# A change to a kernel

A Trainium2 kernel in raw Bass. Each change is traced through the code before it is run; then its result is given, and at the end why.

## The inputs

The reference program's inputs, by name, type and shape:

~~~text
L0_attn_x: float32 [2, 1024, 128]
L0_attn_w_dw: float32 [128, 3]
L0_attn_w_pw: float32 [128, 128]
L0_attn_w_qkv: float32 [384, 128]
L0_attn_w_o: float32 [128, 128]
L0_attn_w_gate: float32 [128, 128]
L0_attn_b_gate: float32 [128]
L0_attn_ln_g: float32 [128]
L0_attn_ln_b: float32 [128]
L0_attn_w_moe_gate: float32 [4, 128]
L0_attn_w1: float32 [4, 512, 128]
L0_attn_b1: float32 [4, 512]
L0_attn_w2: float32 [4, 128, 512]
L0_attn_b2: float32 [4, 128]
L0_ffn_wg: float32 [128, 8]
L0_ffn_w_gate: float32 [8, 128, 512]
L0_ffn_w_down: float32 [8, 512, 128]
L0_c: float32 [2, 128]
L0_wmod: float32 [128, 768]
~~~

## The kernel

This version passes the check below. Parts that the changes do not touch are left out, as marked.

~~~python
from contextlib import ExitStack
import concourse.bass as bass
from concourse import mybir
F32 = mybir.dt.float32
F32R = mybir.dt.float32r
BF16 = mybir.dt.bfloat16
U32 = mybir.dt.uint32
ALU = mybir.AluOpType
ACT = mybir.ActivationFunctionType
AX = mybir.AxisListType
P = 128
BATCH, SEQ, D = 2, 1024, 128
TOKENS = BATCH * SEQ
TILES = TOKENS // P
BT = 4
NBLK = TILES // BT
# ... lines 17 to 19 left out
GROUPS = ((0, 4), (4, 4), (8, 4), (12, 2), (14, 2))
NG = len(GROUPS)
# ... lines 22 to 41 left out
def block_kernel(nc, x, small, proj, wmod, w1, w2, b2, w_up, w_down, const, cmask, out):
    with ExitStack() as ctx:
        def sb(name, shape, dt=F32):
            return ctx.enter_context(nc.sbuf_tensor(name, shape, dt))
        def sem(name):
            return ctx.enter_context(nc.semaphore(name))
# ... lines 48 to 50 left out
        B_D, B_Q, B_KV, B_M, B_UP, B_DN = 0, 1, 2, 4, (5, 6), 7
# ... lines 52 to 66 left out
        x_sb = sb("x_sb", [P, TILES, D])
        x2 = sb("x2", [P, TILES, D])
        h3r = sb("h3r", [P, TILES, ROW])
# ... lines 70 to 87 left out
        rden = sb("rden", [P, 2, HEADS])
        att = sb("att", [P, 2, D])
        attT = sb("attT", [P, W])
        gate = wmod_sb[:, 0:W]
        x2T = attT
        h2T = sb("h2T", [P, W])
        h2h, h2l = sb("h2h", [P, 2, W], F32R), sb("h2l", [P, 2, W], F32R)
        hid = sb("hid", [P, 2, FC, W])
        acc = sb("acc", [P, BT, D])
        gwT = sb("gwT", [P, P])
        gwp = sb("gwp", [P, 2, P])
        h3T = sb("h3T", [P, W])
        st = sb("st", [P, BT, 6])
        mv = [sb(f"mv{i}", [P, TILES, 2]) for i in range(3)]
        ve = [sb(f"ve{i}", [P, TILES]) for i in range(3)]
        rstd = [sb(f"rstd{i}", [P, TILES]) for i in range(3)]
        shift = [sb(f"shift{i}", [P, TILES]) for i in range(2)]
        mhalf = sb("mhalf", [P, BT])
        zero = wuh[:, 0:2, :].bitcast(F32).rearrange("p e f -> p (e f)")
        scT = sb("scT", [P, 2])
        scb = sb("scb", [P, 2, P])
        modT = sb("modT", [P, 2, 2])
        hbg = sb("hbg", [P, 1])
        modb = sb("modb", [P, BATCH, 4, D])
        gtmp = sb("gtmp", [P, 2, BATCH, D])
        sm = sb("sm", [P, BT, 4])
        sm_r = sb("sm_r", [P, 2, BT])
        lg = sb("lg", [P, BT, E2])
        top = sb("top", [P, BT, E2])
        topi = sb("topi", [P, BT, E2], U32)
        ex = sb("ex", [P, 2, BT])
        gt_ = sb("gt_", [P, BT])
        rt = sb("rt", [P, 4, BT, E2])
        ohb = sb("ohb", [P, TILES, 2 * E2], BF16)
        before = sb("before", [P, NG, 2 * E2], BF16)
        chose = sb("chose", [P, 2 * E2])
        exps = sb("exps", [P, TILES, 2])
        loc = sb("loc", [P, 3, BT])
        dest = sb("dest", [P, TILES, 2])
        past = sb("past", [P, 2, BT])
        dest_i = sb("dest_i", [P, TILES, 2], U32)
        count = sb("count", [P, E2])
        addr = sb("addr", [P, 4, BT])
        back_i = sb("back_i", [P, E2, BT], U32)
        back = wide[:, 0:TILES * 2 * D].rearrange("p (k t d) -> p k t d", t=TILES, k=2)
        second, trash, in_first, row_w = (
            acc[:, 0, i * E2 * BT:(i + 1) * E2 * BT].rearrange("p (e t) -> p e t", e=E2) for i in range(4))
        def gate_rows(e):
            return (conv if e % 2 == 0 else diff)[:].rearrange("p (t d) -> p t d", t=BT)
        def rows(e):
            return phi[:, e % 2].rearrange("p t d -> p (t d)")[:, 0:BT * ROW].rearrange("p (t d) -> p t d", t=BT)
        L = lambda n: [sem(f"{n}_{i}") for i in range(NBLK)]
        x_in = L("x_in")
        small_in, mod_in, proj_in, w2_in, wd_in = (sem(n) for n in ("small_in", "mod_in", "proj_in", "w2_in", "wd_in"))
        wst_in = [sem(f"wst_in_{i}") for i in range(3)]
        w_high, w_split = sem("w_high"), sem("w_split")
        zero_ready, zeroed = sem("zero_ready"), sem("zeroed")
        sc_ready, scb_ready, mod_ps, mod_ready = (sem(n) for n in ("sc_ready", "scb_ready", "mod_ps", "mod_ready"))
        pads_ready, v_ones = sem("pads_ready"), sem("v_ones")
        modb_ready, rot0_ready, exp0_ready, phi0_ready = (
            sem(n) for n in ("modb_ready", "rot0_ready", "exp0_ready", "phi0_ready"))
        dve_step, pool_step = sem("dve_step"), sem("pool_step")
        var_ready = [sem(f"var{i}_ready") for i in range(3)]
        rstd_ready = [sem(f"rstd{i}_ready") for i in range(3)]
        xh_ready, hT_ps, hT_ready, taps_ready, conv0_ready, conv_ready, pw_ps, x1_ready, diff_ready = (
            sem(n) for n in ("xh_ready", "hT_ps", "hT_ready", "taps_ready", "conv0_ready", "conv_ready", "pw_ps", "x1_ready",
                             "diff_ready"))
        qkv_ps, qkv_ready, rot_parts, rot_ready, exp_ready, phi_ready = (
            sem(n) for n in ("qkv_ps", "qkv_ready", "rot_parts", "rot_ready", "exp_ready", "phi_ready"))
        kv_ready, cum_ps, tail_ps, qT_ps, qT_ready, cum_read, tail_read, state_ready, att_ready, attT_ps, attT_ready = (
            sem(n) for n in ("kv_ready", "cum_ps", "tail_ps", "qT_ps", "qT_ready", "cum_read", "tail_read",
                             "state_ready", "att_ready", "attT_ps", "attT_ready"))
        og_ps, gate_ready, x2T_ready, x2_ps, x2_ready, xm_ready, h2T_ps, h2T_ready, h2_split = (
            sem(n) for n in ("og_ps", "gate_ready", "x2T_ready", "x2_ps", "x2_ready", "xm_ready", "h2T_ps",
                             "h2T_ready", "h2_split"))
        mix_ps, mix_shift, mix_exp, mix_ready, gwT_ps, gwT_ready, b2_ps, acc_ready, x3_ready, h2_high = (
            sem(n) for n in ("mix_ps", "mix_shift", "mix_exp", "mix_ready", "gwT_ps", "gwT_ready", "b2_ps",
                             "acc_ready", "x3_ready", "h2_high"))
        up_ps, hid_ready, down_ps, down_added, last_ps, last_added = (
            sem(n) for n in ("up_ps", "hid_ready", "down_ps", "down_added", "last_ps", "last_added"))
        h3_ready, h3T_ps, h3T_ready, route_ps, route_shift, route_exp, onehot_ready, before_ready, pos_ps, dest_ready = (
            sem(n) for n in ("h3_ready", "h3T_ps", "h3T_ready", "route_ps", "route_shift", "route_exp",
                             "onehot_ready", "before_ready", "pos_ps", "dest_ready"))
        firsts_in = sem("firsts_in")
        seconds_in = [sem(f"seconds_in_{q}") for q in range(NG)]
        rows_in = [sem(f"rows_in_{e}") for e in range(E2)]
        rowsT_ps, rowsT_hi, rowsT_lo, eup_ps, ehid_ready, edown_ps, eout_ready, back_i_ready = (
            sem(n) for n in ("rowsT_ps", "rowsT_hi", "rowsT_lo", "eup_ps", "ehid_ready", "edown_ps", "eout_ready",
                             "back_i_ready"))
        chosen_written = [sem(f"chosen_written_{i}") for i in range(2)]
        back_in = [L(f"back_in{k}") for k in range(2)]
        comb_ready, stored = sem("comb_ready"), sem("stored")
        LAG = BT + 3
        STEPS = NBLK * E1 + LAG
        LAST = NBLK - 1
        HALF_BANKS = ((7, 2), (3, 4))
        LAST_BANKS = (6, 7, 0, 1)
        def live(blk):
            return 0 <= blk < NBLK
        def qkv_bank(t):
            blk, j = divmod(t, BT)
            return ((B_Q, B_KV, B_KV + 1, B_M), (B_Q, B_UP[0], B_UP[1], B_Q))[min(blk, 1)][j] if blk < 3 else B_Q
        def pw_bank(blk):
            return B_DN if 1 <= blk <= 2 else B_D
        def route_bank(q):
            return B_D if q < LAST - 1 else B_Q
        def mix_bank(e):
            return B_DN
        def cols(ap, blk, pad):
            o = pad + (blk % BPB) * W
            return ap[:, blk // BPB, o:o + W]
        def wait_phi(engine, t):
            if t == 0:
                engine.wait_ge(phi0_ready, 1)
            else:
                engine.wait_ge(phi_ready, t // BT + 1)
        def up_weights(k):
            return (wuh, wul) if k // E1 == 1 else (w1h, w1l)
        def tiles(ap, blk):
            return ap[:, blk * BT:(blk + 1) * BT]
        def group(ap, g):
            t, n = GROUPS[g]
            return ap[:, t:t + n]
        def hidden(e, c):
            if e < NBLK * E1 - 2:
                return hid[:, e % 2, c, :]
            if e == NBLK * E1 - 2:
                return kv[:].rearrange("p i n -> p (i n)")[:, c * W:(c + 1) * W]
            half = (rot_b, qk)[c // 2]
            return half[:].rearrange("p t d -> p (t d)")[:, c % 2 * W:(c % 2 + 1) * W]
        def xstage(e):
            return (xh if e % 2 == 0 else xm)[:]
        def gelus(act, e):
            for c in range(FC):
                u = e * FC + c
                act.wait_ge(eup_ps, u + 1)
                if e >= 2 and c == 0:
                    act.wait_ge(edown_ps, 2 * (e - 1))
                if e < 2 and c == 0:
                    act.wait_ge(last_ps, 4)
                nc.scalar.activation(hid[:, e % 2, c, :], ps[:, 2 + c, :], ACT.Gelu).then_inc(ehid_ready, 1)
        def load_back(engine, k):
            for half in chosen_written:
                engine.wait_ge(half, 16 * BT * E2 // 2)
            cv = chosen[0:2 * TOKENS, :].rearrange("(k b p t) d -> p k b (t d)", k=2, b=NBLK, p=P)
            for b in range(NBLK):
                engine.dma_start(tiles(back[:, k], b).rearrange("p t d -> p (t d)"), cv[:, k, b]) \
                    .then_inc(back_in[k][b], 16)
        block = ctx.enter_context(nc.Block())
        @block.sync
        def _(sp):
            xv = x.rearrange("b (t p) d -> p (b t) d", p=P)
            ov = out.rearrange("b (t p) d -> p (b t) d", p=P)
            sp.dma_start(tiles(x_sb, 0), tiles(xv, 0)).then_inc(x_in[0], 16)
            sp.dma_start(s_sb[:], small).then_inc(small_in, 16)
            sp.dma_start(c_sb[:], const).then_inc(small_in, 16)
            sp.dma_start(cm_sb[:], cmask).then_inc(small_in, 16)
            sp.dma_start(wmod_sb[:], wmod).then_inc(mod_in, 16)
            sp.dma_start(tiles(x_sb, 1), tiles(xv, 1)).then_inc(x_in[1], 16)
            sp.dma_start(proj_sb[:], proj).then_inc(proj_in, 16)
            sp.dma_start(wst[:], w1).then_inc(wst_in[0], 16)
            for b in range(2, NBLK):
                sp.dma_start(tiles(x_sb, b), tiles(xv, b)).then_inc(x_in[b], 16)
            sp.dma_start(w2_sb[:], w2).then_inc(w2_in, 16)
            sp.dma_start(b2_sb[:], b2).then_inc(w2_in, 16)
            sp.dma_start(wd_sb[:], w_down).then_inc(wd_in, 16)
            sp.wait_ge(zero_ready, 1)
            for e in range(E2):
                sp.dma_start(line[e * CAP:(e + 1) * CAP, :].rearrange("(p r) d -> p (r d)", p=P),
                             zero[:, 0:BT * ROW]).then_inc(zeroed, 16)
            cz = chosen[0:2 * TOKENS, :].rearrange("(p r) d -> p (r d)", p=P)
            for i in range(BT):
                sp.dma_start(cz[:, i * 1024:(i + 1) * 1024], zero).then_inc(zeroed, 16)
            for half in range(2):
                sp.wait_ge(w_split, E1 * (half + 1))
                sp.dma_start(wst[:], w_up[:, half * E1:(half + 1) * E1, :]).then_inc(wst_in[1 + half], 16)
            sp.wait_ge(firsts_in, 16 * TILES)
            for q in range(NG):
                sp.wait_ge(seconds_in[q], 16 * GROUPS[q][1])
            for e in range(E2):
                if e >= 2:
                    sp.wait_ge(rowsT_ps, e - 1)
                    sp.wait_ge(back_i_ready, e - 1)
                sp.dma_start(rows(e).rearrange("p t d -> p (t d)"), line[e * CAP:(e + 1) * CAP, :].rearrange("(p t) d -> p (t d)", p=P)) \
                    .then_inc(rows_in[e], 16)
            load_back(sp, 0)
            for b in range(NBLK):
                sp.wait_ge(comb_ready, b + 1)
                sp.dma_start(tiles(ov, b), tiles(x_sb, b)).then_inc(stored, 16)
            sp.wait_ge(stored, 16 * NBLK)
        @block.gpsimd
        def _(pool):
            g = nc.gpsimd
            n = [0]
            def step(ins):
                n[0] += 1
                ins.then_inc(pool_step, 1)
                return n[0]
            g.memset(zero, 0.0).then_inc(zero_ready, 1)
            a = step(g.memset(mhalf[:], -0.5))
            g.memset(gwp[:], 0.0)
            g.memset(before[:, 0, :], 0.0)
            for par in range(2):
                for j in range(BT):
                    last = g.memset(vx[:, par, j, DH * HEADS:NH9], 1.0)
            last.then_inc(v_ones, 1)
            pool.wait_ge(pool_step, a)
            def inv_std3(q):
                pool.wait_ge(var_ready[2], q + 1)
                pool.wait_ge(pool_step, step(g.tensor_scalar(group(ve[2], q), group(mv[2], q)[:, :, 1], LN_EPS, None,
                                                             ALU.add)))
                g.tensor_tensor(group(rstd[2], q), group(ve[2], q), mhalf[:, 0:GROUPS[q][1]], ALU.pow) \
                    .then_inc(rstd_ready[2], 1)
            def inv_std(i, blk):
                pool.wait_ge(var_ready[i], blk + 1)
                a = step(g.tensor_scalar(tiles(ve[i], blk), tiles(mv[i], blk)[:, :, 1], LN_EPS, None, ALU.add))
                a = step(g.tensor_scalar(tiles(shift[i], blk), tiles(mv[i], blk)[:, :, 0], -1.0, None, ALU.mult))
                pool.wait_ge(pool_step, a)
                ins = g.tensor_tensor(tiles(rstd[i], blk), tiles(ve[i], blk), mhalf[:], ALU.pow)
                pool.wait_ge(pool_step, step(ins))
                g.tensor_tensor(tiles(shift[i], blk), tiles(shift[i], blk), tiles(rstd[i], blk), ALU.mult) \
                    .then_inc(rstd_ready[i], 1)
            def split(k):
                hi, lo = (w[:, k % E1, :] for w in up_weights(k))
                pool.wait_ge(w_high, k + 1)
                g.tensor_tensor(lo, wst[:, k % E1, :], hi.bitcast(F32), ALU.subtract).then_inc(w_split, 1)
            def difference(blk):
                pool.wait_ge(x1_ready, blk + 1)
                if blk >= 1:
                    pool.wait_ge(og_ps, blk)
                g.tensor_tensor(diff[:], cols(x1T, blk, 1), cols(x1T, blk, 0), ALU.subtract) \
                    .then_inc(diff_ready, 1)
            def residual3(blk):
                pool.wait_ge(down_added, (blk + 1) * E1)
                ga = modb[:, blk // BPB, 0, None, :].broadcast_to([P, BT, D])
                pool.wait_ge(pool_step, step(g.tensor_tensor(acc[:], acc[:], ga, ALU.mult)))
                g.tensor_tensor(tiles(x_sb, blk), acc[:], tiles(x_sb, blk), ALU.add).then_inc(x3_ready, 1)
            def rotate_sum(blk):
                pool.wait_ge(rot_parts, blk)
                a = phi[:, blk % 2]
                g.tensor_tensor(a, a, rot_b[:], ALU.add).then_inc(rot_ready, 1)
            def scatter(k, t, done):
                g.indirect_dma_start(out=line,
                                     out_offset=bass.IndirectOffsetOnAxis(dest_i[:, t, k:k + 1], 0),
                                     in_=h3r[:, t, :], in_offset=None).then_inc(done, 16)
            def scatters(q, which=(1, 0), j0=0, j1=BT):
                t0, n = GROUPS[q]
                pool.wait_ge(dest_ready, q + 1)
                for k in which:
                    if k == 0 and q >= 1 and j0 == 0:
                        pool.wait_ge(seconds_in[q - 1], 16 * GROUPS[q - 1][1])
                    for t in range(t0 + j0, t0 + min(n, j1)):
                        scatter(k, t, firsts_in if k == 0 else seconds_in[q])
            inv_std(0, 0)
            inv_std(0, 1)
            for s in range(STEPS):
                b, f = divmod(s, BT)
                if f == 3 and b >= 2 and live(b + 1):
                    rotate_sum(b + 1)
                if f == 2 and live(b - 1):
                    inv_std(1, b - 1)
                if f == 2 and b < 2:
                    rotate_sum(b + 1)
                if f == 0 and live(b - 3):
                    residual3(b - 3)
                if f == 1 and live(b - 3):
                    inv_std3(b - 3)
                if f == 1 and b - 4 == 1:
                    scatters(1, (1,))
                if f == 2 and live(b + 2):
                    inv_std(0, b + 2)
                if f == 3 and live(b):
                    difference(b)
                if s < 2 * E1:
                    split(s)
                if f == 2 and b - 4 == 0:
                    scatters(0)
                if f == 2 and b - 4 == 1:
                    scatters(1, (0,))
            scatters(LAST - 1, (1,), 0, 3)
            inv_std3(LAST)
            scatters(LAST - 1, (1,), 3, 4)
            scatters(LAST - 1, (0,), 0, 2)
            inv_std3(LAST + 1)
            scatters(LAST - 1, (0,), 2, 4)
            scatters(LAST)
            scatters(LAST + 1)
            for e in range(E1):
                split(2 * E1 + e)
            for e in range(E2):
                for j in range(BT):
                    pool.wait_ge(eout_ready, BT * e + j + 1)
                    g.indirect_dma_start(out=chosen, out_offset=bass.IndirectOffsetOnAxis(back_i[:, e, j:j + 1], 0),
                                         in_=xstage(e)[:, j, :], in_offset=None).then_inc(chosen_written[e % 2], 16)
        @block.scalar
        def _(act):
            a_ = nc.scalar
            act.wait_ge(small_in, 48)
            a_.activation(scT[:], s_sb[:, S_C:S_C + 2], ACT.Silu).then_inc(sc_ready, 1)
            def normalise(i, blk, src, dst, done):
                act.wait_ge(rstd_ready[i], blk + 1)
                for j in range(BT):
                    t = BT * blk + j
                    last = a_.activation(dst[:, j, :], src[:, t, :], ACT.Identity, bias=shift[i][:, t:t + 1],
                                         scale=rstd[i][:, t:t + 1])
                last.then_inc(done, 1)
            def modulation_rows():
                act.wait_ge(mod_ps, 2)
                for b in range(BATCH):
                    last = a_.activation(modb[:, b].rearrange("p m d -> p (m d)"), ps[:, B_UP[b], :], ACT.Copy)
                last.then_inc(modb_ready, 1)
            def high_part(k):
                act.wait_ge(wst_in[k // E1], 16)
                if k == E1:
                    act.wait_ge(zeroed, 16 * (E2 + BT))
                if k == 2 * E1:
                    act.wait_ge(up_ps, NBLK * E1 * FC)
                a_.activation(up_weights(k)[0][:, k % E1, :], wst[:, k % E1, :], ACT.Copy).then_inc(w_high, 1)
            def xhat(blk):
                if blk >= 1:
                    act.wait_ge(hT_ps, blk)
                normalise(0, blk, x_sb, xh, xh_ready)
            def xhat2(blk):
                if blk >= 1:
                    act.wait_ge(h2T_ps, blk)
                normalise(1, blk, x2, xm, xm_ready)
            def hT_evac(blk):
                b = blk // BPB
                act.wait_ge(hT_ps, blk + 1)
                if blk == 0:
                    act.wait_ge(mod_ready, 1)
                    act.wait_ge(pads_ready, 1)
                a_.activation(cols(hT, blk, 2), ps[:, B_D, :], ACT.Identity, bias=modT[:, 0, b:b + 1],
                              scale=modT[:, 1, b:b + 1]).then_inc(hT_ready, 1)
                if blk == LAST:
                    act.wait_ge(hT_ready, blk + 1)
# ... lines 424 to 489 left out
            def silu(u):
# ... lines 491 to 494 left out
                if e == NBLK * E1 - 2:
                    act.wait_ge(tail_ps, TILES)
# ... lines 497 to 501 left out
            def h3T_evac(q):
                n = GROUPS[q][1] * P
# ... lines 504 to 507 left out
            def route_exps(q):
                n = GROUPS[q][1]
# ... lines 510 to 527 left out
            for s in range(STEPS):
# ... lines 529 to 534 left out
                def query(s):
                    if s < TILES:
                        qT_evac(s)
                def attended(s):
                    if 1 <= s <= TILES:
# ... lines 540 to 600 left out
            for q in range(LAST, NG):
# ... lines 602 to 613 left out
        def _(dve):
# ... lines 615 to 835 left out
            def residual3(q):
                t, n = GROUPS[q]
# ... lines 838 to 842 left out
            def stats3(q):
                n = GROUPS[q][1]
# ... lines 845 to 852 left out
            def norm3(q):
                t0, n = GROUPS[q]
# ... lines 855 to 866 left out
            def route_a(q):
                n = GROUPS[q][1]
# ... lines 869 to 892 left out
                if q < NG - 1:
                    v.tensor_tensor(before[:, q + 1, :], before[:, q, :], chose[:], ALU.add).then_inc(before_ready, 1)
            def route_b(q):
                n = GROUPS[q][1]
                tail = group(h3r, q)
                v.tensor_copy(tail[:, :, D], group(c_sb[:, C_TOK:C_TOK + TILES], q))
# ... lines 899 to 903 left out
            def route_c(q):
                n = GROUPS[q][1]
# ... lines 906 to 911 left out
                if q == NG - 1:
# ... lines 913 to 953 left out
            for s in range(STEPS):
# ... lines 955 to 970 left out
                if s + 1 < TILES and (f != 3 or b == 0):
# ... lines 972 to 974 left out
                if s < TILES:
# ... lines 976 to 1073 left out
        def _(pe):
# ... lines 1075 to 1219 left out
            def h3_transposes(q):
                t0, n = GROUPS[q]
# ... lines 1222 to 1226 left out
            def route_logits(q):
                pe.wait_ge(h3T_ready, q + 1)
                claim(route_bank(q), route_shift, q + 1)
                for j in range(GROUPS[q][1]):
# ... lines 1231 to 1233 left out
            def positions(q):
                t0, n = GROUPS[q]
# ... lines 1236 to 1250 left out
            def warm(products, bank=B_M):
                if bank in freed:
                    pe.wait_ge(*freed[bank])
                for _ in range(products):
                    mm(ps[:, bank, 0:2 * P], ones, cm_sb[:].rearrange("p m n -> p (m n)"))
            pe.wait_ge(small_in, 48)
            modulation()
            warm(7)
# ... lines 1259 to 1263 left out
            for s in range(STEPS):
# ... lines 1265 to 1278 left out
                def attention(order):
                    for part in order:
                        if part == "q" and s < TILES:
                            q_transpose(s)
                            if s in (0, 3, 4):
                                warm((8, 0, 0, 14, 10)[s], B_DN)
                        if part == "a" and 1 <= s <= TILES:
                            att_transpose(s - 1)
                        if part == "p" and s < TILES:
                            prefix(s)
                if f == 0:
# ... lines 1290 to 1297 left out
                    if b == 0:
                        warm(8, B_DN)
                    if live(b - 1):
                        out_and_gate(b - 1)
                    if b == 1:
                        warm(6, B_DN)
                    ups(2)
                    if live(b - 2):
                        mix_bias(b - 2)
                    if live(b - 4):
                        positions(b - 4)
                if f == 1:
                    ups(0)
                    attention("q")
                    if live(b + 1):
                        pointwise(b + 1)
                    attention("p")
                    if live(b - 1):
                        x2_transposes(b - 1)
                    if live(b + 1):
                        qkv(BT * (b + 1))
                    ups(2)
                    if live(b + 1):
                        qkv(BT * (b + 1) + 1)
                    downs()
                    if live(b + 1):
                        qkv(BT * (b + 1) + 2)
                    attention("a")
                if f == 2:
                    if live(b + 1):
                        qkv(BT * (b + 1) + 3)
                    ups(0)
                    if live(b - 3):
                        h3_transposes(b - 3)
                    attention("qp")
                    if b == 1:
                        warm(14, B_DN)
                    if live(b - 1):
                        transposes(B_D, xm, xm_ready, b, h2T_ps, h2T_ready)
                    ups(2)
                    if live(b - 3):
                        route_logits(b - 3)
                    downs()
                    attention("a")
                if f == 3:
                    attention("qp" if b == 1 else "q")
                    if b == 1:
                        warm(6, B_DN)
                    if live(b - 1):
                        mix_logits(b - 1)
                    ups(0)
                    attention("" if b == 1 else "p")
                    downs()
                    ups(2)
                    attention("a")
                    if b == 0:
                        warm(10, B_DN)
            E0 = LAST * E1
            last_downs(0, E0 + 3)
            positions(LAST - 1)
            last_downs(1, E0)
            last_downs(1, E0 + 1)
            last_downs(1, E0 + 2)
            last_downs(1, E0 + 3)
            h3_transposes(LAST)
            route_logits(LAST)
            positions(LAST)
            h3_transposes(LAST + 1)
            route_logits(LAST + 1)
            positions(LAST + 1)
            def rows_transpose(e):
                pe.wait_ge(rows_in[e], 16)
                claim(e % 2, rowsT_lo, e + 1)
                for j in range(BT):
                    last = m.transpose(ps[:, e % 2, j * P:(j + 1) * P], rows(e)[:, j, 0:D], ident)
                last.then_inc(rowsT_ps, 1)
            def expert_up(e):
                pe.wait_ge(rowsT_lo, e + 1)
                pe.wait_ge(w_split, E1 + e + 1)
                wh, wl = up_weights(E1 + e)
                for c in range(FC):
                    u = e * FC + c
                    claim(2 + c, ehid_ready, u + 1)
# ... lines 1381 to 1390 stand in the diff
            expert_up(0)
            pe.wait_ge(wd_in, 16)
            for e in range(E2):
                if e + 2 < E2:
                    rows_transpose(e + 2)
                if e + 1 < E2 - 1:
                    expert_up(e + 1)
                if e < E2 - 1:
                    for j in range(BT):
                        if j % 2 == 0:
                            claim(6 + j // 2, eout_ready, BT * e + j + 2)
                        last = down_tile(6 + j // 2, j, wd_sb[:, e], hid[:, e % 2], ehid_ready, e * FC)
                        if j % 2 == 1:
                            last.then_inc(edown_ps, 1)
            expert_up(E2 - 1)
            for j in range(BT):
                claim(LAST_BANKS[j], eout_ready, BT * (E2 - 1) + j + 1)
                down_tile(LAST_BANKS[j], j, wd_sb[:, E2 - 1], hid[:, (E2 - 1) % 2], ehid_ready, (E2 - 1) * FC) \
                    .then_inc(edown_ps, 1)
def kernel(**inputs):
    import ml_dtypes
    import numpy as np
    import concourse.bacc as bacc
    from concourse.bass_utils import run_bass_kernel_spmd
    a = {k: np.asarray(v) for k, v in inputs.items()}
    f = np.float32
    col = lambda v: v.reshape(-1, P).T
    small = np.concatenate([
        a["L0_attn_w_dw"], col(a["L0_attn_b_gate"]), col(a["L0_attn_ln_g"]), col(a["L0_attn_ln_b"]),
        a["L0_attn_w_moe_gate"].T, col(a["L0_attn_b1"]), a["L0_ffn_wg"], a["L0_c"].T], axis=1)
    proj = np.concatenate([a["L0_attn_w_pw"].T, a["L0_attn_w_qkv"].T, a["L0_attn_w_o"].T, a["L0_attn_w_gate"].T],
                          axis=1)
    w1 = a["L0_attn_w1"].transpose(2, 0, 1)
    w2 = a["L0_attn_w2"].reshape(E1, D, FC, P).transpose(3, 0, 2, 1)
    b2 = np.zeros((P, BT, D), f)
    for j in range(BT):
        b2[j * E1:(j + 1) * E1, j, :] = a["L0_attn_b2"]
    w_up = a["L0_ffn_w_gate"].transpose(1, 0, 2)
    w_down = a["L0_ffn_w_down"].reshape(E2, FC, P, D).transpose(2, 0, 1, 3)
    const = np.zeros((P, N_CONST), f)
    i = np.arange(P)
    const[:, C_ID:C_ID + P] = i[:, None] == i
    const[:, C_TRI:C_TRI + P] = i[:, None] <= i
    const[:, C_BD:C_BD + NH9] = (i // DH)[:, None] == np.arange(NH9) % HEADS
    inv = (f(1) / f(10000) ** (np.arange(0, DH, 2, dtype=f) / f(DH))).astype(f)
    theta = (np.arange(SEQ, dtype=f)[:, None] * inv).astype(f)
    cos = np.repeat(np.cos(theta), 2, axis=1).reshape(TPB, P, DH).transpose(1, 0, 2)
    sin = (np.repeat(np.sin(theta), 2, axis=1) * np.tile([-1, 1], DH // 2)).reshape(TPB, P, DH).transpose(1, 0, 2)
    const[:, C_COS:C_COS + TPB * DH] = cos.reshape(P, -1)
    const[:, C_SIN:C_SIN + TPB * DH] = sin.reshape(P, -1)
    const[:, C_EXP:C_EXP + E2] = np.arange(E2)
    t = np.arange(TILES)
    const[:, C_TOK:C_TOK + TILES] = t // BT * W + i[:, None] * BT + t % BT + 1
    const[:, C_SLOT:C_SLOT + BT] = np.arange(BT) + i[:, None] * BT
    const[:, C_TRASH:] = 2 * TOKENS + 1 + np.arange(E2 * BT) * P + i[:, None]
    cmask = np.stack([i[:, None] < i, np.ones((P, P), bool)], axis=1).astype(ml_dtypes.bfloat16)
    arrays = {"x": a["L0_attn_x"], "small": small, "proj": proj, "wmod": a["L0_wmod"], "w1": w1, "w2": w2,
              "b2": b2, "w_up": w_up, "w_down": w_down, "const": const, "cmask": cmask}
    arrays = {f"in_{k}": np.ascontiguousarray(v) for k, v in arrays.items()}
    nc = bacc.Bacc("TRN2", target_bir_lowering=False, num_devices=1)
    args = [nc.dram_tensor(k, v.shape, mybir.dt.from_np(v.dtype), kind="ExternalInput").ap()
            for k, v in arrays.items()]
    args.append(nc.dram_tensor("out", (BATCH, SEQ, D), F32, kind="ExternalOutput").ap())
    block_kernel(nc, *args)
    r = run_bass_kernel_spmd(nc, [arrays], core_ids=[0])
    return r.results[0]["out"]
~~~

## The check

Each version is built for the chip and then run in the instruction-level simulator with its race detector on. The run must end, and the outputs must be finite and agree with the reference within bounds. A version can fail by a data race, a semaphore race, a deadlock, NaN or inf, wrong values, a read of memory that it has not written, or a refusal by the build. The simulator fills memory that was never written with NaN and refuses most reads of bytes that still belong to an earlier tile.

## Change 1, to the kernel above

~~~diff
--- before.py
+++ after.py
@@ -1381,10 +1381,16 @@
                     w_ = slice(c * P, (c + 1) * P)
                     three_pass(ps[:, 2 + c, :], wh[:, e % E1, w_], wl[:, e % E1, w_], h2h[:, e % 2, :],
                                h2l[:, e % 2, :]).then_inc(eup_ps, 1)
-            pe.wait_ge(seconds_in[LAST], 16 * GROUPS[LAST][1])
-            warm(36)
-            pe.wait_ge(seconds_in[LAST + 1], 16 * GROUPS[LAST + 1][1])
-            warm(16)
+            for i in range(2):
+                pe.wait_ge(seconds_in[LAST], 16 * (i + 1))
+                warm(11)
+            for i in range(2):
+                pe.wait_ge(seconds_in[LAST + 1], 16 * (i + 1))
+                warm(20)
+            pe.wait_ge(firsts_in, 16 * (TILES - 1))
+            warm(11)
+            pe.wait_ge(firsts_in, 16 * TILES)
+            warm(14)
             rows_transpose(0)
             rows_transpose(1)
             warm(6)
~~~

### Trace

1. The diff has one hunk, in the PE program between `positions(LAST + 1)` with its helper definitions and `rows_transpose(0)`.
   - Removed: full wait on `seconds_in[LAST]` with `warm(36)`, full wait on `seconds_in[LAST + 1]` with `warm(16)`.
   - Added: waits at 16 and 32 on `seconds_in[LAST]`, each followed by `warm(11)`.
   - Added: waits at 16 and 32 on `seconds_in[LAST + 1]`, each followed by `warm(20)`.
   - Added: `firsts_in` at `16 * (TILES - 1)` with `warm(11)`, then at `16 * TILES` with `warm(14)`.
   - Touched: PSUM bank `B_M` = 4, semaphores `seconds_in[3]`, `seconds_in[4]`, `firsts_in`. No SBUF or DRAM buffer changes, and no increment is added.

2. Constants. BATCH·SEQ = 2048 tokens, so TILES = 16, NBLK = 4, LAST = 3. `GROUPS[3]` is (12, 2) and `GROUPS[4]` is (14, 2). The loops of two trips therefore wait at 16 and 32, and 32 equals the old full count. `firsts_in` receives one 16 per tile, 16 × 16 = 256 in all; the new waits are at 240 and 256. No threshold exceeds what is produced.

3. Can the new waits deadlock? The producers are on Pool: `scatters(LAST)` waits for `dest_ready` 4, `scatters(LAST + 1)` for `dest_ready` 5. These depend on `positions(LAST)` and `positions(LAST + 1)`, both issued by PE before the new waits. Inside `scatters(4)` the `k == 0` part waits for `seconds_in[3]` at 32, produced by Pool's own earlier scatters. Nothing in those scatters waits for `rowsT_ps`, `eup_ps` or `edown_ps`. `split(2 * E1 + e)` follows the scatters on Pool, so its wait for `w_high` does not hold them up. The counts only grow and no printed line clears them. No cycle shows.

4. The added products. `warm` does `mm(ps[:, bank, 0:2 * P], ones, cm_sb...)`, 256 fp32 columns, half of one 2 KiB bank. The number rises from 52 to 22 + 40 + 25 = 87. Operands are those the earlier `warm(7)` already read after `small_in` reached 48.
   Who else has bank 4? `expert_up` uses banks `2 + c`; with `hidden` indexing `c // 2` over two halves, c runs 0..3 and bank 4 belongs to c = 2. Its first use is `expert_up(0)`, later in PE order, and the skill states that matmuls start and complete in program order. Earlier readers of bank 4 are covered by `if bank in freed: pe.wait_ge(*freed[bank])`, executed by each `warm` call. The body of `claim` is left out, but bank use here is of the same kind before and after the change. The extra products open no new PSUM access pair.

5. Does the data path lose an ordering? The rows that `rows_transpose` reads are loaded by sync, which itself waits for `firsts_in` at 256 and every `seconds_in[q]` at full count, then increments `rows_in[e]`; PE waits `pe.wait_ge(rows_in[e], 16)`. The removed PE waits only paced the warming. No scattered byte is read by PE on the strength of the new waits, so values and initialisation do not depend on them.

6. What can satisfy `pe.wait_ge(seconds_in[LAST], 16)`? The increments come from `scatter(1, 12, seconds_in[3])` and `scatter(1, 13, seconds_in[3])`. The code issuing them is:
   `for t in range(t0 + j0, t0 + min(n, j1)): scatter(k, t, ...)`
   with no wait between t = 12 and t = 13. Both indirect DMAs can be in flight together on the same semaphore. Each adds 16 as up to 16 separate +1 writes from engines that finish independently. The Trainium skill's DMA page warns of this arrangement: with two DMAs in flight sharing one semaphore, a wait for the first multiple can pass through the second DMA's early completions.
   Example: 11 increments from tile 12 and 5 from tile 13 make 16 while neither DMA is complete. The wait at 16 identifies no particular completion. The wait at 32 is sound, since it needs every increment of the semaphore.

7. Is there some ordering that closes this? Both scatters are on the Pool queue. The same skill page says DMAs through one engine or queue are not ordered in their writes. The only wait in `scatters` before them is `dest_ready`, shared by both; the wait on `seconds_in[q - 1]` belongs to the `k == 0` part and concerns another group. For q = 3 the order is seconds 12, 13, then firsts, and nothing stands between 12 and 13. The suspicion stays open.

8. The other partial waits. `seconds_in[4]` at 16 has the same form with tiles 14 and 15. `firsts_in` at 240: `scatters(4)` issues the firsts of tiles 14 and 15 back to back, and firsts of earlier groups are never awaited on Pool before them. The missing 16 may belong to any tile still in flight, so 240 is ambiguous too. `firsts_in` at 256 is full.

9. How does that compare with the printed waits on shared DMA semaphores? `small_in` at 48, `zeroed` at 16·(E2+BT), `seconds_in[q]` at 16·n, `firsts_in` at 256, `chosen_written` at full half and `stored` at 16·NBLK all ask for the final total. Where an intermediate point is needed, the code has separate semaphores: `x_in[b]`, `wst_in[i]`, `rows_in[e]`, `back_in[k][b]`. The three partial waits are a new kind among the printed lines; the left-out ones cannot be weighed.

10. Weighing. Deadlock, PSUM conflict and wrong values close by steps 3, 4 and 5. What remains is the wait at 16 on `seconds_in[LAST]`, met first in PE order, which increments of two unordered scatters can meet in any mixture. It guards only warming products, so outputs would stay right, but a race detector judging semaphores need not care what is guarded. The forecast is a semaphore race at that wait; the doubt is whether the detector treats two DMAs of one Pool queue as ordered.

Verdict before the run: it fails with a semaphore race (chance of passing: 17 in 100).

### Result

The version failed with a semaphore race.

~~~text
SemaphoreRace: PE (I-3766) waits for semaphore $199 seconds_in_3 >= 16, which can be met by Pool (I-343) (incremented it to 16) and also by Pool (I-346) (incremented it to 32): on hardware the wait may pass after either.
~~~

## Trying a fix

Steps 6 to 8: Pool's I-343 and I-346 are the tile 12 and 13 scatters on `seconds_in_3`; PE's I-3766 is the first wait at 16. Tile 14's wait and `firsts_in` at 240 slip alike. Separate semaphores give each stage a full count without serialising Pool.

~~~diff
--- before.py
+++ after.py
@@ -181,4 +181,10 @@
         STEPS = NBLK * E1 + LAG
         LAST = NBLK - 1
+        early_in = [sem(f"early_in_{i}") for i in range(2)]
+        last_in = sem("last_in")
+        def wait_seconds(engine, q):
+            if q >= LAST:
+                engine.wait_ge(early_in[q - LAST], 16)
+            engine.wait_ge(seconds_in[q], 16 * (GROUPS[q][1] - (1 if q >= LAST else 0)))
         HALF_BANKS = ((7, 2), (3, 4))
         LAST_BANKS = (6, 7, 0, 1)
@@ -262,7 +268,8 @@
                 sp.wait_ge(w_split, E1 * (half + 1))
                 sp.dma_start(wst[:], w_up[:, half * E1:(half + 1) * E1, :]).then_inc(wst_in[1 + half], 16)
-            sp.wait_ge(firsts_in, 16 * TILES)
+            sp.wait_ge(firsts_in, 16 * (TILES - 1))
+            sp.wait_ge(last_in, 16)
             for q in range(NG):
-                sp.wait_ge(seconds_in[q], 16 * GROUPS[q][1])
+                wait_seconds(sp, q)
             for e in range(E2):
                 if e >= 2:
@@ -336,7 +343,12 @@
                 for k in which:
                     if k == 0 and q >= 1 and j0 == 0:
-                        pool.wait_ge(seconds_in[q - 1], 16 * GROUPS[q - 1][1])
+                        wait_seconds(pool, q - 1)
                     for t in range(t0 + j0, t0 + min(n, j1)):
-                        scatter(k, t, firsts_in if k == 0 else seconds_in[q])
+                        done = firsts_in if k == 0 else seconds_in[q]
+                        if k == 1 and q >= LAST and t == t0:
+                            done = early_in[q - LAST]
+                        if k == 0 and t == TILES - 1:
+                            done = last_in
+                        scatter(k, t, done)
             inv_std(0, 0)
             inv_std(0, 1)
@@ -1382,13 +1394,13 @@
                     three_pass(ps[:, 2 + c, :], wh[:, e % E1, w_], wl[:, e % E1, w_], h2h[:, e % 2, :],
                                h2l[:, e % 2, :]).then_inc(eup_ps, 1)
-            for i in range(2):
-                pe.wait_ge(seconds_in[LAST], 16 * (i + 1))
+            for done in (early_in[0], seconds_in[LAST]):
+                pe.wait_ge(done, 16)
                 warm(11)
-            for i in range(2):
-                pe.wait_ge(seconds_in[LAST + 1], 16 * (i + 1))
+            for done in (early_in[1], seconds_in[LAST + 1]):
+                pe.wait_ge(done, 16)
                 warm(20)
             pe.wait_ge(firsts_in, 16 * (TILES - 1))
             warm(11)
-            pe.wait_ge(firsts_in, 16 * TILES)
+            pe.wait_ge(last_in, 16)
             warm(14)
             rows_transpose(0)
~~~

Each PE stage now waits for the whole total of its semaphore: 16 on the four for seconds, 240 on `firsts_in`, 16 on `last_in`. Sync and Pool still wait for every scatter they waited for before. Three semaphores are added, which likely stay within 256, as `seconds_in_3` is $199 and few follow. A left-out wait for an old total would deadlock, but the printed users look complete. A pass is likely. Chance of passing: 89 in 100.

The patched version passed the check.

The pass confirms that no stage meets a race once each PE wait takes a full total. The hunks for `seconds_in[4]` and for `firsts_in` at 240 are not proven singly. The patch cures the fault for the check and keeps all six warming stages; it costs three semaphores. "few follow" is wrong: 21 plus `E2` printed ones do. That no left-out line waits for an old total was a guess. No chip ran it.

## Why change 1 failed

The deciding rule is in the Trainium skill's DMA page: a completion is up to 16 separate +1 writes, and DMAs in flight together can fill each other's count on a shared semaphore. Before the change, PE waited for the full total of 32, which no mixture of partial completions can reach.

By the code, a chip's values would not be harmed: the early wait guards only `warm(11)`, and the rows reach PE through `rows_in[e]`.

On a chip. Only the checker objects to this; by the code and the pages no harm to the result on a chip follows (not run).

The trace in hindsight. The forecast was right. Steps 6 and 7 decided it, and both hold. The result settles step 10's doubt: for this wait the detector does not treat the increments of these two DMAs of one Pool queue as ordered. Step 8's ambiguity on `seconds_in[4]` at 16 and `firsts_in` at 240 was never reported by a run. In the patched version both numbers remain, but each is now the whole total of its semaphore. Step 4 rested partly on the left-out body of `claim` and the unseen contents of `freed`, but the finding does not depend on them.

To carry over. When a change waits for part of the total on a semaphore that several DMAs increment, check every increment that the wait does not count. It is safe if it is ordered after the wait, or after the increments that the wait counts; issue from one queue alone gives neither order. If neither holds, make the order with a wait, wait for the full total, or give each separately awaited DMA or group its own semaphore. The check applies this even where the wait only paces filler work.
